# A change to a kernel

A Trainium2 kernel in Tile. Each change is traced through the code before it is run; then its result is given, and at the end why.

## The inputs

The reference program's inputs, by name, type and shape:

~~~text
x: float32 [4, 512, 256]
ctx_1024: float32 [4, 512, 256]
L0_attn_norm_w: float32 [2, 256]
L0_attn_in_proj_w: float32 [2, 1024, 256]
L0_attn_conv_w: float32 [2, 512, 4]
L0_attn_conv_b: float32 [2, 512]
L0_attn_x_proj_w: float32 [2, 48, 512]
L0_attn_dt_w: float32 [2, 512, 16]
L0_attn_dt_b: float32 [2, 512]
L0_attn_A_log: float32 [2, 512, 16]
L0_attn_Dp: float32 [2, 512]
L0_attn_out_w: float32 [2, 256, 512]
L0_xattn_Wq: float32 [256, 256]
L0_xattn_bq: float32 [256]
L0_xattn_Wk: float32 [256, 256]
L0_xattn_bk: float32 [256]
L0_xattn_Wv: float32 [256, 256]
L0_xattn_bv: float32 [256]
L0_xattn_Wo: float32 [256, 256]
L0_xattn_bo: float32 [256]
L0_ffn_Wg: float32 [256, 8]
L0_ffn_Wu: float32 [8, 256, 512]
L0_ffn_Wd: float32 [8, 512, 256]
L0_ffn_W1: float32 [256, 512]
L0_ffn_W2: float32 [512, 256]
~~~

## The kernel

This version passes the check below. Parts that the changes do not touch are left out, as marked.

~~~python
from contextlib import ExitStack
import numpy as np
import concourse.bass as bass
import concourse.tile as tile
from concourse import mybir
from concourse._compat import with_exitstack
from concourse.masks import make_identity
F32 = mybir.dt.float32
I32 = mybir.dt.int32
AF = mybir.ActivationFunctionType
ALU = mybir.AluOpType
AX = mybir.AxisListType
PSUM = bass.MemoryType.PSUM
P = 128
B, L, D = 4, 512, 256
KD = D // P
TB = L // P
NL = 2
EI = 512
NE = EI // P
NS = 16
RK = 16
DBC = RK + 2 * NS
KC = 4
PAD = KC - 1
BETA = 0.6
EPS = 1e-5
NH, HD = 16, 16
HS = 32
NG = NH * HS // P
QSCALE = 1.0 / float(np.sqrt(HD))
NX = 8
FF = 512
NF = FF // P
NTB = B * TB
TOP = 2
ROWS = B * L
NB = B * L * TOP // P + NX - 1
SPARE = NX
C_CW, C_CB, C_DTB, C_DP = 0, KC, KC + 1, KC + 2
NPC = KC + 3
NQ = 4
QP = P // NQ
SQ = NS // NQ
def blocks(ap):
    return ap.rearrange("(c p) f -> p c f", p=P)
@with_exitstack
# ... lines 48 to 73 left out
):
    nc = tc.nc
    const = ctx.enter_context(tc.tile_pool(name="const", bufs=1))
    small = ctx.enter_context(tc.tile_pool(name="small", bufs=4))
    xs = const.tile([P, B, TB, D], F32, name="xs")
    ident = const.tile([P, P], F32, name="ident")
    make_identity(nc, ident)
    neghalf = const.tile([P, TB], F32, name="neghalf")
    nc.vector.memset(neghalf, -0.5)
    def inv_sqrt(var):
        ve = small.tile([P, TB], F32, name="ve")
        nc.vector.tensor_scalar_add(ve, var, EPS)
        rstd = small.tile([P, TB], F32, name="rstd")
        nc.gpsimd.tensor_tensor(rstd, ve, neghalf, ALU.pow)
        return rstd
    def layernorm(dst, src):
        mv = small.tile([P, TB, 2], F32, name="mv")
        for t in range(TB):
            st = small.tile([P, nc.vector.BN_STATS_DIM], F32, name="st")
            nc.vector.bn_stats(st, src[:, t, :])
            nc.vector.bn_aggr(mv[:, t, :], st)
        rstd = inv_sqrt(mv[:, :, 1])
        for t in range(TB):
            nc.vector.tensor_scalar(
                dst[:, t, :], src[:, t, :], mv[:, t, 0:1], rstd[:, t : t + 1], ALU.subtract, ALU.mult
            )
    def transposed(psum, dst, src, evacuate):
        for k in range(KD):
            pt = psum.tile([P, L], F32, tag="mm", name="pt")
            for t in range(TB):
                nc.tensor.transpose(pt[:, t * P : (t + 1) * P], src[:, t, k * P : (k + 1) * P], ident)
            evacuate(dst[:, k, :], pt, k)
    def by_halves(dst, pt, k):
        if k % 2 == 0:
            nc.scalar.copy(dst, pt)
        else:
            nc.vector.tensor_copy(dst, pt)
    kept = ctx.enter_context(tc.tile_pool(name="kept", bufs=1, space=bass.MemoryType.DRAM))
    kept_k = [kept.tile([D, L], F32, name=f"kept_k{b}") for b in range(B)]
    kept_q = [kept.tile([D, L], F32, name=f"kept_q{b}") for b in range(B)]
    kept_v = [kept.tile([L, D], F32, name=f"kept_v{b}") for b in range(B)]
    rows_in = kept.tile([NX * ROWS + SPARE * P, D], F32, name="rows_in")
    def queries(b, bank, new, wqs, bqs):
        xn = new([P, TB, D], "xn")
        mv = small.tile([P, TB, 2], F32, name="mv")
        for t in range(TB):
            st = small.tile([P, nc.vector.BN_STATS_DIM], F32, name="st")
            nc.vector.bn_stats(st, xs[:, b, t, :])
            nc.vector.bn_aggr(mv[:, t, :], st)
            yield False
        low = small.tile([P, TB], F32, name="low")
        nc.vector.tensor_scalar_mul(low, mv[:, :, 0], -1.0)
        rstd = inv_sqrt(mv[:, :, 1])
        nc.gpsimd.tensor_tensor(low, low, rstd, ALU.mult)
        yield True
        for t in range(TB):
            nc.scalar.activation(
                xn[:, t, :], xs[:, b, t, :], AF.Identity, bias=low[:, t : t + 1], scale=rstd[:, t : t + 1]
            )
        yield True
        xnT = new([P, KD, L], "xnT")
        for k in range(KD):
            pt = bank("pt")
            for t in range(TB):
                nc.tensor.transpose(pt[:, t * P : (t + 1) * P], xn[:, t, k * P : (k + 1) * P], ident)
            yield True
            nc.scalar.copy(xnT[:, k, :], pt)
            yield False
        qs = new([P, KD, L], "qs")
        for m in range(KD):
            pq = bank("pq")
            for k in range(KD):
                nc.tensor.matmul(
                    pq, wqs[:, k, m * P : (m + 1) * P], xnT[:, k, :], start=(k == 0), stop=(k == KD - 1)
                )
            yield True
            nc.scalar.activation(qs[:, m, :], pq, AF.Identity, bias=bqs[:, m : m + 1], scale=QSCALE)
            yield False
        nc.sync.dma_start(blocks(kept_q[b]), qs)
        yield False
    with ExitStack() as ph:
        hold = ph.enter_context(tc.tile_pool(name="ssm_hold", bufs=1))
        wp = ph.enter_context(tc.tile_pool(name="ssm_w", bufs=1))
        wp2 = ph.enter_context(tc.tile_pool(name="ssm_w2", bufs=2))
        dram = ph.enter_context(tc.tile_pool(name="ssm_dram", bufs=2, space=bass.MemoryType.DRAM))
        pre1 = ph.enter_context(tc.tile_pool(name="ssm_pre1", bufs=1))
        pre2 = ph.enter_context(tc.tile_pool(name="ssm_pre2", bufs=2))
        pre3 = ph.enter_context(tc.tile_pool(name="ssm_pre3", bufs=3))
        pre4 = ph.enter_context(tc.tile_pool(name="ssm_pre4", bufs=4))
        ring2 = ph.enter_context(tc.tile_pool(name="ssm_ring2", bufs=2))
        ring3 = ph.enter_context(tc.tile_pool(name="ssm_ring3", bufs=3))
        ps_beta = ph.enter_context(tc.tile_pool(name="ssm_ps_beta", bufs=1, space=PSUM))
        ps_v = ph.enter_context(tc.tile_pool(name="ssm_ps_v", bufs=1, space=PSUM))
        ps_y = ph.enter_context(tc.tile_pool(name="ssm_ps_y", bufs=2, space=PSUM))
        ps = ph.enter_context(tc.tile_pool(name="ssm_ps", bufs=2, space=PSUM))
        ph.enter_context(tc.manual_schedule())
        joined = hold.tile([P, QP], F32, name="joined")
        for q in range(NQ):
            rows = slice(q * QP, (q + 1) * QP)
            nc.vector.tensor_copy(joined[rows], ident[rows, rows])
        beta = ps_beta.tile([P, 2, L], F32, name="beta")
        nc.vector.memset(beta, BETA)
        nc.vector.memset(beta[:, :, 0:1], 0.0)
        decays = [hold.tile([P, 2, L], F32, name=f"decay{i}") for i in range(4)]
        for dA in decays:
            nc.vector.memset(dA[:, :, 0:1], 0.0)
        xpads = [hold.tile([P, PAD + L], F32, name=f"xpad{i}") for i in range(2)]
        for t in xpads:
            nc.vector.memset(t[:, 0:PAD], 0.0)
        nothing = hold.tile([P, 2 * D], F32, name="nothing")
        nc.gpsimd.memset(nothing, 0.0)
        def emptied(r, step=8 * P):
            nc.sync.dma_start(
                rows_in[r : r + step, :].rearrange("(p j c) d -> p j (c d)", p=P, c=2),
                nothing.unsqueeze(1).to_broadcast([P, step // P // 2, 2 * D]),
            )
            return r + step
        def keys_values():
            wkv = ring2.tile([P, KD, 2 * D], F32, tag="h", name="wkv")
            nc.sync.dma_start(wkv[:, :, :D], blocks(wkT))
            nc.sync.dma_start(wkv[:, :, D:], blocks(wvT))
            bvs = ring2.tile([P, 2, L], F32, tag="h", name="bvs")
            nc.sync.dma_start(bvs[:, 0, :D], bv.partition_broadcast(P))
            bks = small.tile([P, KD], F32, name="bks")
            nc.sync.dma_start(bks, bk)
            for b in range(B):
                cT = ring3.tile([P, KD, L], F32, tag="m", name="cT")
                nc.sync.dma_start(cT, blocks(ctxT[b]))
                ks = ring3.tile([P, KD, L], F32, tag="hc", name="ks")
                for m in range(KD):
                    pk = ps_y.tile([P, L], F32, tag="y", name="pk")
                    for k in range(KD):
                        nc.tensor.matmul(
                            pk, wkv[:, k, m * P : (m + 1) * P], cT[:, k, :], start=(k == 0), stop=(k == KD - 1)
                        )
                    yield
                    nc.vector.tensor_scalar(ks[:, m, :], pk, bks[:, m : m + 1], None, ALU.add)
                nc.sync.dma_start(blocks(kept_k[b]), ks)
                vs = ring3.tile([P, TB, D], F32, tag="hc", name="vs")
                for t in range(0, TB, 2):
                    pv = ps_y.tile([P, 2, D], F32, tag="y", name="pv")
                    for i in range(2):
                        for k in range(KD):
                            nc.tensor.matmul(
                                pv[:, i, :],
                                cT[:, k, (t + i) * P : (t + i + 1) * P],
                                wkv[:, k, D:],
                                start=(k == 0),
                                stop=(k == KD - 1),
                            )
                    yield
                    nc.vector.tensor_tensor(
                        vs[:, t : t + 2, :], pv, bvs[:, :1, :D].to_broadcast([P, 2, D]), ALU.add
                    )
                nc.sync.dma_start(blocks(kept_v[b]), vs)
        weights = {}
        def load_weights(l):
            nw = wp.tile([P, KD], F32, name="nw")
            nc.sync.dma_start(nw, norm_w[l].rearrange("(k p) -> p k", p=P), allow_slow_non_contiguous=True)
            inw = [None, None]
            inw[0] = wp.tile([P, KD, EI], F32, name="inw0")
            nc.sync.dma_start(inw[0], blocks(in_wT[l])[:, :, :EI])
            chn = wp.tile([P, NE, NPC], F32, name="chn")
            nc.sync.dma_start(chn, blocks(chan[l]))
            xpw = wp.tile([P, NE, DBC], F32, name="xpw")
            nc.sync.dma_start(xpw, blocks(xp_wT[l]))
            dtw = wp.tile([RK, EI], F32, name="dtw")
            nc.sync.dma_start(dtw, dt_wT[l])
            outw = wp2.tile([P, NE, D], F32, name="outw")
            nc.sync.dma_start(outw, blocks(out_wT[l]))
            negA = wp2.tile([P, NE, NQ, SQ], F32, name="negA")
            nc.sync.dma_start(negA, a_log[l])
            nc.scalar.activation(negA, negA, AF.Exp)
            nc.vector.tensor_scalar_mul(negA, negA, -1.0)
            taps = wp.tile([P, NE, KC, P], F32, name="taps")
            diagD = wp2.tile([P, NE, P], F32, name="diagD")
            for e in range(NE):
                for k in range(KC):
                    nc.scalar.activation(taps[:, e, k, :], ident, AF.Copy, scale=chn[:, e, C_CW + k : C_CW + k + 1])
                nc.scalar.activation(diagD[:, e, :], ident, AF.Copy, scale=chn[:, e, C_DP : C_DP + 1])
            weights[l] = nw, inw, chn, xpw, dtw, outw, negA, taps, diagD
        made = {}
        stored = set()
        def bank(name):
            return ps.tile([P, L], F32, tag="mm", name=name)
        def inner(l, half, xnT, m):
            pp = bank("pp")
            for k in range(KD):
                nc.tensor.matmul(
                    pp,
                    weights[l][1][half][:, k, m * P : (m + 1) * P],
                    xnT[:, k, :],
                    start=(k == 0),
                    stop=(k == KD - 1),
                )
            return pp
        def prologue(l, b):
            if b == 0:
                load_weights(l)
            nw, inw, chn, xpw, dtw, outw, negA, taps, diagD = weights[l]
            cur = xs[:, b]
            if l == 0:
                xt = pre1.tile([P, TB, D], F32, tag="xn", name="xt")
                nc.sync.dma_start(xt, blocks(x[b]))
                mv = small.tile([P, TB, 2], F32, name="mv")
                for t in range(TB):
                    st = small.tile([P, nc.vector.BN_STATS_DIM], F32, name="st")
                    nc.vector.bn_stats(st, xt[:, t, :])
                    nc.vector.bn_aggr(mv[:, t, :], st)
                low = small.tile([P, TB], F32, name="low")
                nc.vector.tensor_scalar_mul(low, mv[:, :, 0], -1.0)
                rstd = inv_sqrt(mv[:, :, 1])
                nc.gpsimd.tensor_tensor(low, low, rstd, ALU.mult)
                yield
                for t in range(TB):
                    nc.scalar.activation(
                        cur[:, t, :], xt[:, t, :], AF.Identity, bias=low[:, t : t + 1], scale=rstd[:, t : t + 1]
                    )
            else:
                yield
            yield
            ssq = small.tile([P, TB], F32, name="ssq")
            xn = pre1.tile([P, TB, D], F32, tag="xn", name="xn")
            for t in range(TB):
                nc.scalar.activation(xn[:, t, :], cur[:, t, :], AF.Square, accum_out=ssq[:, t : t + 1])
            yield
            nc.vector.tensor_scalar_mul(ssq, ssq, 1.0 / D)
            rstd = inv_sqrt(ssq)
            yield
            for t in range(TB):
                nc.scalar.activation(xn[:, t, :], cur[:, t, :], AF.Copy, scale=rstd[:, t : t + 1])
            yield
            yield
            xnT = pre1.tile([P, KD, L], F32, name="xnT")
            pts = []
            for k in range(KD):
                pts.append(bank("pt"))
                for t in range(TB):
                    nc.tensor.transpose(pts[k][:, t * P : (t + 1) * P], xn[:, t, k * P : (k + 1) * P], ident)
            yield
            for k in range(KD):
                nc.scalar.activation(xnT[:, k, :], pts[k], AF.Copy, scale=nw[:, k : k + 1])
            xb = [pre3.tile([P, 2, L], F32, name="xb") for _ in range(2)]
            for i in range(2):
                pps = []
                for j in range(2):
                    pps.append(inner(l, 0, xnT, 2 * i + j))
                    yield
                    nc.scalar.copy(xpads[j][:, PAD:], pps[j])
                pcs = []
                for j in range(2):
                    pcs.append(bank("pc"))
                    for k in range(KC):
                        nc.tensor.matmul(
                            pcs[j],
                            taps[:, 2 * i + j, k, :],
                            xpads[j][:, k : k + L],
                            start=(k == 0),
                            stop=(k == KC - 1),
                        )
                    yield
                    e = 2 * i + j
                    nc.scalar.activation(xb[i][:, j, :], pcs[j], AF.Silu, bias=chn[:, e, C_CB : C_CB + 1])
            pd = bank("pd")
            for e in range(NE):
                nc.tensor.matmul(
                    pd[:DBC, :], xpw[:, e, :], xb[e // 2][:, e % 2, :], start=(e == 0), stop=(e == NE - 1)
                )
            yield
            dbc = pre2.tile([DBC, L], F32, name="dbc")
            nc.scalar.copy(dbc, pd[:DBC, :])
            rows = dram.tile([DBC, L], F32, name="rows")
            nc.sync.dma_start(rows, dbc)
            bc = []
            for name, first in (("Bs", RK), ("Cs", RK + NS)):
                t = pre2.tile([P, SQ, L], F32, name=name)
                for q in range(NQ):
                    r = first + q * SQ
                    nc.sync.dma_start(
                        t[q * QP : (q + 1) * QP], rows[r : r + SQ, :].partition_broadcast(QP)
                    )
                bc.append(t)
            wide = dram.tile([2, EI, L], F32, name="wide")
            made[l, b] = [None, xb, wide, bc, xnT]
            pas = {}
            def steps_of(i):
                for j in range(2):
                    e = 2 * i + j
                    pas[e] = bank("pa")
                    nc.tensor.matmul(pas[e], dtw[:, e * P : (e + 1) * P], dbc[:RK, :], start=True, stop=True)
            steps_of(0)
            yield
            for i in range(2):
                big = pre1.tile([P, 2, L], F32, name="big")
                u = pre1.tile([P, 2, L], F32, name="u")
# ... lines 369 to 376 left out
                w = pre1.tile([P, 2, L], F32, name="w")
                nc.scalar.activation(w, u, AF.Identity, bias=1.0)
                ln = pre1.tile([P, 2, L], F32, name="ln")
# ... lines 380 to 399 left out
        def gates(s):
            l, b = s
            z = [pre3.tile([P, 2, L], F32, name="z") for _ in range(2)]
            made[s][0] = z
            if b == 0:
                weights[l][1][1] = wp.tile([P, KD, EI], F32, name="inw1")
                nc.sync.dma_start(weights[l][1][1], blocks(in_wT[l])[:, :, EI:])
            for e in range(NE):
                pz = inner(l, 1, made[s][4], e)
                yield
                nc.scalar.activation(z[e // 2][:, e % 2, :], pz, AF.Silu)
        steps = [(l, b) for l in range(NL) for b in range(B)]
        pairs = [(s, e, q) for s in steps for e in range(NE) for q in (0, 2)]
        units = [(i, n) for i in range(len(pairs)) for n in range(SQ)]
        copies = {}
        def copied(i):
            s, e, q = pairs[i]
            wide = made[s][2]
            copies[i] = []
            for k, name in enumerate(("deltas", "dxs")):
                t = ring2.tile([P, 2, L], F32, name=name)
                src = wide[k, e * P + q * QP : e * P + (q + 2) * QP, :].rearrange("(a p) t -> p a t", a=2)
                for r in range(NQ):
                    nc.sync.dma_start(t[r * QP : (r + 1) * QP], src)
                copies[i].append(t)
        entering = {}
        def decayed(u):
            i, n = units[u]
            s, e, q = pairs[i]
            dA = decays[u % len(decays)]
            for j in range(2):
                nc.scalar.activation(
                    dA[:, j, 1:], copies[i][0][:, j, 1:], AF.Exp, scale=weights[s[0]][6][:, e, q + j, n : n + 1]
                )
        def driven(u):
            i, n = units[u]
            Bs = made[pairs[i][0]][3][0]
            m = ring3.tile([P, 2, L], F32, name="m")
            nc.gpsimd.tensor_tensor(m, copies[i][1], Bs[:, n, :].unsqueeze(1).to_broadcast([P, 2, L]), ALU.mult)
            entering[u] = m
        ys = {}
        projections = []
        def scanned(u):
            v = ps_v.tile([P, 2, L], F32, name="v")
# ... lines 444 to 451 left out
            h = ring2.tile([P, 2, L], F32, name="h")
# ... lines 453 to 461 left out
        def weighted(u, h):
            i, n = units[u]
            Cs = made[pairs[i][0]][3][1]
            hc = ring3.tile([P, 2, L], F32, name="hc")
            nc.gpsimd.tensor_tensor(hc, h, Cs[:, n, :].unsqueeze(1).to_broadcast([P, 2, L]), ALU.mult)
            return hc
        def summed(u, hc):
            i, n = units[u]
            s, e, q = pairs[i]
            if (s, e) not in ys:
                ys[s, e] = ps_y.tile([P, L], F32, name="y")
# ... lines 473 to 476 left out
            for j in range(2):
                nc.tensor.matmul(
                    ys[s, e][(q + j) * QP : (q + j + 1) * QP, :],
                    joined,
                    hc[:, j, :],
                    start=False,
                    stop=(n == SQ - 1),
                )
        def finished(s, e):
            l, b = s
            z = made[s][0]
            gated = z[e // 2][:, e % 2, :]
            nc.vector.tensor_tensor(gated, ys.pop((s, e)), gated, ALU.mult)
            if e < NE - 1:
                return
            made.pop(s)
            projections.append(projected(s, z))
        def projected(s, z):
            l, b = s
            outw = weights[l][5]
            if l == NL - 1:
                xt = pre1.tile([P, TB, D], F32, tag="xn", name="xt")
                nc.sync.dma_start(xt, blocks(x[b]))
            for t in range(0, TB, 2):
                po = ps.tile([P, 2, D], F32, tag="mm", name="po")
                for i in range(2):
                    for k in range(NE):
                        nc.tensor.matmul(
                            po[:, i, :],
                            z[k // 2][:, k % 2, (t + i) * P : (t + i + 1) * P],
                            outw[:, k, :],
                            start=(k == 0),
                            stop=(k == NE - 1),
                        )
                yield
                cur = xs[:, b, t : t + 2, :]
                nc.vector.tensor_tensor(cur, cur, po, ALU.add)
                if l == NL - 1:
                    nc.gpsimd.tensor_tensor(cur, cur, xt[:, t : t + 2, :], ALU.add)
            yield
        meanwhile = keys_values()
        for _ in prologue(*steps[0]):
            next(meanwhile, None)
        for _ in meanwhile:
            pass
        AHEAD = 2
        LEAD = 3
        copied(0)
        copied(1)
        background = iter(())
        for u in range(LEAD):
            decayed(u)
        for u in range(AHEAD):
            driven(u)
        before = None
        empty = 0
        def queried():
            wqs = wp.tile([P, KD, EI], F32, name="inw0")
            nc.sync.dma_start(wqs[:, :, :D], blocks(wqT))
            bqs = wp.tile([P, KD], F32, name="nw")
            nc.sync.dma_start(bqs, bq)
            nc.scalar.mul(bqs, bqs, QSCALE)
            where = {"xn": "big", "xnT": "u", "qs": "w"}
            for b in range(B - 1):
                for later in queries(
                    b, bank, lambda shape, name: pre1.tile(shape, F32, tag=where[name], name=name), wqs, bqs
                ):
                    if later:
                        yield
        for u, (i, n) in enumerate(units):
            s, e, q = pairs[i]
            if u % 13 == 12 and empty < NX * ROWS + SPARE * P:
                empty = emptied(empty)
            if n == 0 and (e, q) == (0, 0):
                for _ in background:
                    pass
                k = steps.index(s)
                foreground = gates(s)
                background = prologue(*steps[k + 1]) if k + 1 < len(steps) else queried()
                slot = 0
            if u + LEAD < len(units):
                i2, n2 = units[u + LEAD]
                if n2 == 0 and i2 + 1 < len(pairs):
                    while pairs[i2 + 1] not in stored:
                        next(background)
                    copied(i2 + 1)
                decayed(u + LEAD)
            if u + AHEAD < len(units):
                driven(u + AHEAD)
            h = scanned(u)
            if n == 1 and q == 0 and u > SQ:
                finished(*pairs[i - 1][:2])
            if projections:
                if next(projections[0], s) is s:
                    projections.pop()
            elif slot > 1 and foreground is not None:
                if next(foreground, s) is s:
                    foreground = None
            if slot > 0 and (slot <= 6 or foreground is None):
                next(background, None)
            slot += 1
            hc = weighted(u, h)
            if before is not None:
                summed(*before)
            before = u, hc
        for _ in background:
            pass
        summed(*before)
        finished(*pairs[-1][:2])
        for _ in projections.pop():
            pass
    route = ctx.enter_context(tc.tile_pool(name="route", bufs=1))
    route2 = ctx.enter_context(tc.tile_pool(name="route2", bufs=2))
    dram = ctx.enter_context(tc.tile_pool(name="tables", bufs=1, space=bass.MemoryType.DRAM))
    wgs = route.tile([P, KD, NX], F32, name="wgs")
    nc.sync.dma_start(wgs, blocks(wg))
    ties_to = route.tile([P, NX, NX], F32, name="ties_to")
    nc.gpsimd.memset(ties_to, 1.0)
    nc.gpsimd.affine_select(
        out=ties_to,
        in_=ties_to,
# ... lines 598 to 603 left out
    every = route.tile([P, P], F32, name="every")
    nc.gpsimd.memset(every, 1.0)
    lower = route.tile([P, P], F32, name="lower")
    nc.gpsimd.affine_select(
        out=lower,
        in_=every,
# ... lines 610 to 615 left out
    region = route.tile([P, NX], F32, name="region")
    nc.gpsimd.iota(region, pattern=[[ROWS, NX]], base=1, channel_multiplier=0, allow_small_or_imprecise_dtypes=True)
    chain = route.tile([P, NX, TB], F32, name="chain")
    nc.gpsimd.memset(chain, 1.0)
    nc.gpsimd.memset(chain[:, :, 0:1], 0.0)
    xnTs = [route.tile([P, KD, L], F32, name=f"xnT{b}") for b in range(B)]
    sel = route.tile([P, B, TB, NX], F32, name="sel")
    rank = route.tile([P, B, TB, NX], F32, name="rank")
    place = route.tile([P, B, TB, NX], F32, name="place")
    portion = route.tile([P, B, TB, 2], F32, name="portion")
    counts = [route.tile([P, NX], F32, name=f"counts{b}") for b in range(B + 1)]
    nc.vector.memset(counts[0], 0.0)
    unit_row = route.tile([P, 1], F32, name="unit_row")
    nc.vector.tensor_reduce(
        unit_row, ident.rearrange("p (j r) -> p j r", r=HS)[:, :, HD : HD + 1].rearrange("p j o -> p o j"), AX.X, ALU.add
    )
    def chained(*steps):
        for s in steps:
            yield from s
    def routed(b, bank):
        one = [P, TB, NX]
        two = [P, TB, NX, NX]
        xn = route2.tile([P, TB, D], F32, name="xn")
        mv = small.tile([P, TB, 2], F32, name="mv")
        for t in range(TB):
            st = small.tile([P, nc.vector.BN_STATS_DIM], F32, name="st")
            nc.vector.bn_stats(st, xs[:, b, t, :])
            nc.vector.bn_aggr(mv[:, t, :], st)
            yield False
        rstd = inv_sqrt(mv[:, :, 1])
        yield False
        for t in range(TB):
            nc.vector.tensor_scalar(
                xn[:, t, :], xs[:, b, t, :], mv[:, t, 0:1], rstd[:, t : t + 1], ALU.subtract, ALU.mult
            )
            if t % 2 == 1:
                yield False
        for k in range(KD):
            pt = bank("pt")
            for t in range(TB):
                nc.tensor.transpose(pt[:, t * P : (t + 1) * P], xn[:, t, k * P : (k + 1) * P], ident)
            yield True
            by_halves(xnTs[b][:, k, :], pt, k)
            yield False
        pg = bank("pg")
        for t in range(TB):
            for k in range(KD):
# ... lines 663 to 668 left out
                )
        yield True
        logits = pg[:, : TB * NX].rearrange("p (t e) -> p t e", e=NX)
        stat = small.tile([P, TB], F32, name="stat")
        prob = small.tile(one, F32, name="prob")
# ... lines 674 to 682 left out
        ahead = route2.tile(two, F32, name="ahead")
        ties = route2.tile(two, F32, name="ties")
# ... lines 685 to 701 left out
        tot = small.tile([P, NX, TB], F32, name="tot")
        nc.vector.tensor_copy(tot, pc[:, n : 2 * n].rearrange("p (t e) -> p e t", e=NX))
        run = small.tile([P, NX, TB], F32, name="run")
# ... lines 705 to 725 left out
        pl = small.tile([P, 2, TB], F32, name="pl")
# ... lines 727 to 729 left out
        at = small.tile([P, 2, TB], I32, name="at")
# ... lines 731 to 741 left out
        share = small.tile(one, F32, name="share")
# ... lines 743 to 746 left out
        hit = small.tile(one, F32, name="hit")
        for c in range(2):
# ... lines 749 to 751 left out
            yield False
    def together(*steps):
        steps = list(steps)
        while steps:
            for s in list(steps):
                if next(s, steps) is steps:
                    steps.remove(s)
    att_act = ctx.enter_context(tc.tile_pool(name="att_act", bufs=2))
    att_w = ctx.enter_context(tc.tile_pool(name="att_w", bufs=1))
    wo = att_w.tile([P, KD, D], F32, name="wo")
    nc.sync.dma_start(wo, blocks(woT))
    bos = att_w.tile([P, D], F32, name="bos")
    nc.sync.dma_start(bos, bo.partition_broadcast(P))
    def projected(b, un, bank, ts=range(TB)):
        for t in ts:
# ... lines 767 to 772 left out
            rec = small.tile([P, NH], F32, name="rec")
            nc.vector.reciprocal(rec, heads[:, :, HD])
            on = att_act.tile([P, NH, HD], F32, name="on")
# ... lines 776 to 782 left out
            oT = att_act.tile([P, KD, P], F32, name="oT")
# ... lines 784 to 791 left out
    with ExitStack() as ph:
        wp = ph.enter_context(tc.tile_pool(name="att_hold", bufs=1))
        ring = ph.enter_context(tc.tile_pool(name="att_ring", bufs=2))
        exps = ph.enter_context(tc.tile_pool(name="att_exp", bufs=5))
        ps = ph.enter_context(tc.tile_pool(name="att_ps", bufs=3, space=PSUM))
        ps_o = ph.enter_context(tc.tile_pool(name="att_ps_o", bufs=1, space=PSUM))
        ph.enter_context(tc.manual_schedule())
        qpads, kpads, vpads, tops = [], [], [], []
        for i in range(2):
            q = wp.tile([P, NG, L], F32, name=f"qpad{i}")
            nc.gpsimd.memset(q, 0.0)
            qpads.append(q)
            k = wp.tile([P, NG, L], F32, name=f"kpad{i}")
# ... lines 805 to 808 left out
        for i in range(2):
            t = wp.tile([P, TB, P], F32, name=f"tops{i}")
            nc.vector.memset(t, 0.0)
            tops.append(t)
            v = wp.tile([P, TB, NH, HS], F32, name=f"vpad{i}")
# ... lines 814 to 816 left out
        wqs = wp.tile([P, KD, D], F32, name="wqs")
        nc.sync.dma_start(wqs, blocks(wqT))
        bqs = wp.tile([P, KD], F32, name="bqs")
        nc.sync.dma_start(bqs, bq)
        nc.scalar.mul(bqs, bqs, QSCALE)
        def fetched(b):
            k, q = kpads[b % 2], qpads[b % 2]
            for dst, src in ((k, kept_k[b]), (q, kept_q[b])):
                rows = src.rearrange("(g j r) t -> j r g t", j=P // HS, r=HD)
                for j in range(P // HS):
                    nc.sync.dma_start(dst[j * HS : j * HS + HD], rows[j])
            v = ring.tile([P, TB, NH, HD], F32, tag="wide", name="v")
            nc.sync.dma_start(v.rearrange("p t h d -> p t (h d)"), blocks(kept_v[b]))
            nc.gpsimd.tensor_copy(vpads[b % 2][:, :, :, :HD], v)
            nc.gpsimd.tensor_tensor(
                xs[:, b], xs[:, b], bos.unsqueeze(1).to_broadcast([P, TB, D]), ALU.add
            )
        def bank(name):
            return ps_o.tile([P, L], F32, tag="mm", name=name)
        LEAD = 10
        lowered = {}
        def flipped(u):
            b, g = divmod(u, NG)
            pt = bank("pt")
            for t in range(TB):
                nc.tensor.transpose(pt[:, t * P : (t + 1) * P], tops[u % 2][:, t, :], ident)
            yield True
            q = ring.tile([P, L], F32, name="q")
            nc.vector.tensor_tensor(q, qpads[b % 2][:, g, :], pt, ALU.add)
            lowered[u] = q
            yield False
        def values(u, kb, o, at):
            b, g = divmod(u, NG)
            for j in range(4):
                nc.tensor.matmul(
                    o[j * HS : (j + 1) * HS, :],
                    vpads[b % 2][:, kb, 4 * g + j, :],
                    at[j // 2][:, j % 2, :],
                    start=(kb == 0),
                    stop=(kb == TB - 1),
                )
        fetched(0)
        held = None
        between = queries(B - 1, bank, lambda shape, name: ring.tile(shape, F32, tag="wide", name=name), wqs, bqs)
        un, outs, at = {}, {}, {}
        n = B * NG * 8
        for s in range(-LEAD, n + 2):
# ... lines 864 to 866 left out
            if k == 2 and g == 0 and 0 <= b < B:
                un[b] = att_act.tile([P, NG, L], F32, name="un")
# ... lines 869 to 877 left out
            if here:
                sT = ps.tile([P, 2, L], F32, tag="pair", name="sT")
# ... lines 880 to 883 left out
            if ahead:
# ... lines 885 to 887 left out
                sc = ps.tile([P, 2, L], F32, tag="pair", name="sc")
# ... lines 889 to 902 left out
            if here:
                a = exps.tile([P, 2, L], F32, name="at")
# ... lines 905 to 911 left out
            if k % 2 == 1:
                u3, k3 = divmod(s - 3, 8)
                if u3 >= 0:
                    if k3 == 0:
                        outs[u3] = ps_o.tile([P, L], F32, tag="o", name="o")
# ... lines 917 to 920 left out
        for _ in between:
            pass
    with ExitStack() as ph:
        hold = ph.enter_context(tc.tile_pool(name="ffn_hold", bufs=1))
        act2 = ph.enter_context(tc.tile_pool(name="ffn_act2", bufs=2))
        act6 = ph.enter_context(tc.tile_pool(name="ffn_act6", bufs=6))
        ps = ph.enter_context(tc.tile_pool(name="ffn_ps", bufs=2, space=PSUM))
        ph.enter_context(tc.manual_schedule())
        up = hold.tile([P, KD, FF], F32, name="up")
        nc.sync.dma_start(up, blocks(w1))
        dn = hold.tile([P, NF, D], F32, name="dn")
        nc.sync.dma_start(dn, blocks(w2))
        wus = hold.tile([P, KD, NX * FF], F32, name="wus")
        wds = hold.tile([P, NF, NX * D], F32, name="wds")
# ... lines 935 to 937 left out
        rows_out = dram.tile([NB * P, D], F32, name="rows_out")
        def shared(b):
            hT = act2.tile([P, NF, L], F32, name="hT")
            for f in range(NF):
                pu = ps.tile([P, L], F32, tag="up", name="pu")
# ... lines 943 to 952 left out
            for t in range(TB):
                pw = ps.tile([P, L], F32, tag="down", name="pw")
# ... lines 955 to 965 left out
        def placed():
            wide = [P, NX, NTB]
            full = hold.tile([P, NTB], F32, name="full")
# ... lines 969 to 971 left out
            nth = hold.tile([P, NB], F32, name="nth")
            nc.gpsimd.iota(nth, pattern=[[1, NB]], base=0, channel_multiplier=0, allow_small_or_imprecise_dtypes=True)
            own = hold.tile([P, NB], F32, name="own")
            nc.gpsimd.iota(own, pattern=[[0, NB]], base=0, channel_multiplier=1, allow_small_or_imprecise_dtypes=True)
            begun = hold.tile(wide, F32, name="begun")
# ... lines 977 to 979 left out
            nblk = hold.tile([P, NX], F32, name="nblk")
            nc.vector.tensor_reduce(nblk, begun, AX.X, ALU.add)
            last = hold.tile([P, NX], F32, name="last")
            nc.vector.tensor_tensor_scan(last, every[:, :NX], nblk, 0.0, ALU.mult, ALU.add)
            past = hold.tile([P, NB, NX], F32, name="past")
# ... lines 985 to 990 left out
            whose = hold.tile([P, NB], F32, name="whose")
            nc.vector.tensor_reduce(whose, past, AX.X, ALU.add)
            which = hold.tile([1, NB], I32, name="which")
            nc.vector.tensor_scalar(which, whose[0:1], float(NX - 1), None, ALU.min)
            nc.vector.tensor_tensor(past, past, nblk.unsqueeze(1).to_broadcast([P, NB, NX]), ALU.mult)
            done = hold.tile([P, NB], F32, name="done")
# ... lines 997 to 999 left out
            source = hold.tile([P, NB], I32, name="source")
            nc.vector.scalar_tensor_tensor(source, whose, float(ROWS), done, ALU.mult, ALU.add)
            return which, source, last, nblk
        def found(last, nblk):
            base = hold.tile([P, NX], F32, name="base")
# ... lines 1005 to 1010 left out
            pl = hold.tile([P, 2, NTB], F32, name="pl")
# ... lines 1012 to 1014 left out
            at = hold.tile([P, 2, NTB], I32, name="at")
# ... lines 1016 to 1018 left out
        def bank(name):
            return ps.tile([P, L], F32, tag=next(turns), name=name)
# ... lines 1021 to 1026 left out
        def fetch(i):
            got[i] = act6.tile([P, D], F32, name="xg")
            nc.gpsimd.indirect_dma_start(
                got[i],
                None,
                rows_in,
                bass.IndirectOffsetOnAxis(source[:, i : i + 1], 0),
                bounds_check=NX * ROWS + SPARE * P - 1,
            )
        def turn(i):
            xg = got.pop(i)
            pt = ps.tile([P, L], F32, tag="turn", name="pt")
            for k in range(KD):
                nc.tensor.transpose(pt[:, k * P : (k + 1) * P], xg[:, k * P : (k + 1) * P], ident)
            turned[i] = act2.tile([P, D], F32, name="xgT")
            nc.vector.tensor_copy(turned[i], pt[:, :D])
        def rise(i):
            experts[i] = nc.tensor.value_load(which[0:1, i : i + 1], min_val=0, max_val=NX - 1)
            xgT = turned.pop(i)
            pu = ps.tile([P, L], F32, tag="up", name="pu")
# ... lines 1047 to 1054 left out
            risen[i] = act2.tile([P, FF], F32, name="h")
            nc.scalar.activation(risen[i], pu, AF.Gelu)
        def flip(i):
            h = risen.pop(i)
            pf = ps.tile([P, L], F32, tag="flip", name="pf")
            for f in range(NF):
                nc.tensor.transpose(pf[:, f * P : (f + 1) * P], h[:, f * P : (f + 1) * P], ident)
            flipped[i] = act2.tile([P, FF], F32, name="hgT")
            nc.vector.tensor_copy(flipped[i], pf)
        def fall(i):
            hgT = flipped.pop(i)
            e = experts.pop(i)
            pw = ps.tile([P, L], F32, tag="down", name="pw")
# ... lines 1068 to 1075 left out
            yg = act2.tile([P, D], F32, name="yg")
# ... lines 1077 to 1081 left out
        at = found(last, nblk)
# ... lines 1083 to 1089 left out
        for b in range(B):
            for t in range(TB):
                xt = xs[:, b, t, :]
                for c in range(2):
                    i = b * TB + t
                    yt = act6.tile([P, D], F32, name=f"yt{c}")
# ... lines 1096 to 1141 left out
def kernel(**inputs):
# ... lines 1143 to 1146 left out
    for name, a in _arranged({k: np.asarray(v) for k, v in inputs.items()}).items():
        a = np.ascontiguousarray(a)
        arrays[f"in_{name}_dram"] = a
        args.append(nc.dram_tensor(f"in_{name}_dram", a.shape, mybir.dt.from_np(a.dtype), kind="ExternalInput").ap())
    args.append(nc.dram_tensor("out_0_dram", (B, L, D), F32, kind="ExternalOutput").ap())
# ... lines 1152 to 1156 left out
~~~

## The check

Each version is built for the chip and then run in the instruction-level simulator with its race detector on. The run must end, and the outputs must be finite and agree with the reference within bounds. A version can fail by a data race, a semaphore race, a deadlock, NaN or inf, wrong values, a read of memory that it has not written, or a refusal by the build. The simulator fills memory that was never written with NaN and refuses most reads of bytes that still belong to an earlier tile. Tile gives a tile its slot at its first write; tiles of one tag take their slots in the order in which the code first writes them, while other ready work may be reordered; a deadlock over slots is found when the kernel is built.

## Change 1, to the kernel above

~~~diff
--- before.py
+++ after.py
@@ -151,6 +151,9 @@
             yield False
         nc.sync.dma_start(blocks(kept_q[b]), qs)
         yield False
+    def chained(*steps):
+        for s in steps:
+            yield from s
     with ExitStack() as ph:
         hold = ph.enter_context(tc.tile_pool(name="ssm_hold", bufs=1))
         wp = ph.enter_context(tc.tile_pool(name="ssm_w", bufs=1))
@@ -188,44 +191,6 @@
                 nothing.unsqueeze(1).to_broadcast([P, step // P // 2, 2 * D]),
             )
             return r + step
-        def keys_values():
-            wkv = ring2.tile([P, KD, 2 * D], F32, tag="h", name="wkv")
-            nc.sync.dma_start(wkv[:, :, :D], blocks(wkT))
-            nc.sync.dma_start(wkv[:, :, D:], blocks(wvT))
-            bvs = ring2.tile([P, 2, L], F32, tag="h", name="bvs")
-            nc.sync.dma_start(bvs[:, 0, :D], bv.partition_broadcast(P))
-            bks = small.tile([P, KD], F32, name="bks")
-            nc.sync.dma_start(bks, bk)
-            for b in range(B):
-                cT = ring3.tile([P, KD, L], F32, tag="m", name="cT")
-                nc.sync.dma_start(cT, blocks(ctxT[b]))
-                ks = ring3.tile([P, KD, L], F32, tag="hc", name="ks")
-                for m in range(KD):
-                    pk = ps_y.tile([P, L], F32, tag="y", name="pk")
-                    for k in range(KD):
-                        nc.tensor.matmul(
-                            pk, wkv[:, k, m * P : (m + 1) * P], cT[:, k, :], start=(k == 0), stop=(k == KD - 1)
-                        )
-                    yield
-                    nc.vector.tensor_scalar(ks[:, m, :], pk, bks[:, m : m + 1], None, ALU.add)
-                nc.sync.dma_start(blocks(kept_k[b]), ks)
-                vs = ring3.tile([P, TB, D], F32, tag="hc", name="vs")
-                for t in range(0, TB, 2):
-                    pv = ps_y.tile([P, 2, D], F32, tag="y", name="pv")
-                    for i in range(2):
-                        for k in range(KD):
-                            nc.tensor.matmul(
-                                pv[:, i, :],
-                                cT[:, k, (t + i) * P : (t + i + 1) * P],
-                                wkv[:, k, D:],
-                                start=(k == 0),
-                                stop=(k == KD - 1),
-                            )
-                    yield
-                    nc.vector.tensor_tensor(
-                        vs[:, t : t + 2, :], pv, bvs[:, :1, :D].to_broadcast([P, 2, D]), ALU.add
-                    )
-                nc.sync.dma_start(blocks(kept_v[b]), vs)
         weights = {}
         def load_weights(l):
             nw = wp.tile([P, KD], F32, name="nw")
@@ -239,19 +204,26 @@
             nc.sync.dma_start(xpw, blocks(xp_wT[l]))
             dtw = wp.tile([RK, EI], F32, name="dtw")
             nc.sync.dma_start(dtw, dt_wT[l])
+            negA = wp2.tile([P, NE, NQ, SQ], F32, name="negA")
+            nc.sync.dma_start(negA, a_log[l])
             outw = wp2.tile([P, NE, D], F32, name="outw")
             nc.sync.dma_start(outw, blocks(out_wT[l]))
-            negA = wp2.tile([P, NE, NQ, SQ], F32, name="negA")
-            nc.sync.dma_start(negA, a_log[l])
             nc.scalar.activation(negA, negA, AF.Exp)
             nc.vector.tensor_scalar_mul(negA, negA, -1.0)
             taps = wp.tile([P, NE, KC, P], F32, name="taps")
             diagD = wp2.tile([P, NE, P], F32, name="diagD")
+            weights[l] = nw, inw, chn, xpw, dtw, outw, negA, taps, diagD
+        def diagonals(l):
+            chn, taps, diagD = weights[l][2], *weights[l][7:]
+            def scaled(dst, column):
+                if l == 0:
+                    nc.gpsimd.tensor_scalar(dst, ident, column, None, ALU.mult)
+                else:
+                    nc.scalar.activation(dst, ident, AF.Copy, scale=column)
             for e in range(NE):
                 for k in range(KC):
-                    nc.scalar.activation(taps[:, e, k, :], ident, AF.Copy, scale=chn[:, e, C_CW + k : C_CW + k + 1])
-                nc.scalar.activation(diagD[:, e, :], ident, AF.Copy, scale=chn[:, e, C_DP : C_DP + 1])
-            weights[l] = nw, inw, chn, xpw, dtw, outw, negA, taps, diagD
+                    scaled(taps[:, e, k, :], chn[:, e, C_CW + k : C_CW + k + 1])
+                scaled(diagD[:, e, :], chn[:, e, C_DP : C_DP + 1])
         made = {}
         stored = set()
         def bank(name):
@@ -268,13 +240,14 @@
                 )
             return pp
         def prologue(l, b):
-            if b == 0:
-                load_weights(l)
-            nw, inw, chn, xpw, dtw, outw, negA, taps, diagD = weights[l]
             cur = xs[:, b]
             if l == 0:
                 xt = pre1.tile([P, TB, D], F32, tag="xn", name="xt")
                 nc.sync.dma_start(xt, blocks(x[b]))
+            if b == 0:
+                load_weights(l)
+            nw, inw, chn, xpw, dtw, outw, negA, taps, diagD = weights[l]
+            if l == 0:
                 mv = small.tile([P, TB, 2], F32, name="mv")
                 for t in range(TB):
                     st = small.tile([P, nc.vector.BN_STATS_DIM], F32, name="st")
@@ -283,27 +256,43 @@
                 low = small.tile([P, TB], F32, name="low")
                 nc.vector.tensor_scalar_mul(low, mv[:, :, 0], -1.0)
                 rstd = inv_sqrt(mv[:, :, 1])
+                rms = small.tile([P, TB], F32, name="rms")
+                nc.gpsimd.tensor_tensor(rms, rstd, rstd, ALU.mult)
+                nc.gpsimd.tensor_tensor(rms, rms, mv[:, :, 1], ALU.mult)
+                nc.gpsimd.tensor_scalar(rms, rms, EPS, None, ALU.add)
+                nc.gpsimd.tensor_tensor(rms, rms, neghalf, ALU.pow)
                 nc.gpsimd.tensor_tensor(low, low, rstd, ALU.mult)
-                yield
+                both = small.tile([P, TB, 2], F32, name="both")
+                nc.gpsimd.tensor_tensor(both[:, :, 0], rstd, rms, ALU.mult)
+                nc.gpsimd.tensor_tensor(both[:, :, 1], low, rms, ALU.mult)
+                yield
+                if b == 0:
+                    diagonals(l)
+                xn = pre1.tile([P, TB, D], F32, tag="big", name="xn")
                 for t in range(TB):
                     nc.scalar.activation(
-                        cur[:, t, :], xt[:, t, :], AF.Identity, bias=low[:, t : t + 1], scale=rstd[:, t : t + 1]
+                        xn[:, t, :], xt[:, t, :], AF.Identity, bias=both[:, t, 1:2], scale=both[:, t, 0:1]
                     )
+                yield
+                for _ in range(4 if b > 0 else 0):
+                    yield
             else:
-                yield
-            yield
-            ssq = small.tile([P, TB], F32, name="ssq")
-            xn = pre1.tile([P, TB, D], F32, tag="xn", name="xn")
-            for t in range(TB):
-                nc.scalar.activation(xn[:, t, :], cur[:, t, :], AF.Square, accum_out=ssq[:, t : t + 1])
-            yield
-            nc.vector.tensor_scalar_mul(ssq, ssq, 1.0 / D)
-            rstd = inv_sqrt(ssq)
-            yield
-            for t in range(TB):
-                nc.scalar.activation(xn[:, t, :], cur[:, t, :], AF.Copy, scale=rstd[:, t : t + 1])
-            yield
-            yield
+                if b == 0:
+                    diagonals(l)
+                yield
+                yield
+                ssq = small.tile([P, TB], F32, name="ssq")
+                xn = pre1.tile([P, TB, D], F32, tag="xn", name="xn")
+                for t in range(TB):
+                    nc.scalar.activation(xn[:, t, :], cur[:, t, :], AF.Square, accum_out=ssq[:, t : t + 1])
+                yield
+                nc.vector.tensor_scalar_mul(ssq, ssq, 1.0 / D)
+                rstd = inv_sqrt(ssq)
+                yield
+                for t in range(TB):
+                    nc.scalar.activation(xn[:, t, :], cur[:, t, :], AF.Copy, scale=rstd[:, t : t + 1])
+                yield
+                yield
             xnT = pre1.tile([P, KD, L], F32, name="xnT")
             pts = []
             for k in range(KD):
@@ -313,6 +302,11 @@
             yield
             for k in range(KD):
                 nc.scalar.activation(xnT[:, k, :], pts[k], AF.Copy, scale=nw[:, k : k + 1])
+            if l == 0:
+                for t in range(TB):
+                    nc.scalar.activation(
+                        cur[:, t, :], xt[:, t, :], AF.Identity, bias=low[:, t : t + 1], scale=rstd[:, t : t + 1]
+                    )
             xb = [pre3.tile([P, 2, L], F32, name="xb") for _ in range(2)]
             for i in range(2):
                 pps = []
@@ -514,45 +508,92 @@
                 if l == NL - 1:
                     nc.gpsimd.tensor_tensor(cur, cur, xt[:, t : t + 2, :], ALU.add)
             yield
-        meanwhile = keys_values()
-        for _ in prologue(*steps[0]):
-            next(meanwhile, None)
-        for _ in meanwhile:
-            pass
+        background = prologue(*steps[0])
+        while pairs[1] not in stored:
+            next(background)
         AHEAD = 2
         LEAD = 3
         copied(0)
         copied(1)
-        background = iter(())
         for u in range(LEAD):
             decayed(u)
         for u in range(AHEAD):
             driven(u)
         before = None
         empty = 0
-        def queried():
-            wqs = wp.tile([P, KD, EI], F32, name="inw0")
-            nc.sync.dma_start(wqs[:, :, :D], blocks(wqT))
+        def kept_from():
+            wqk = wp.tile([P, KD, EI], F32, name="inw0")
+            nc.sync.dma_start(wqk[:, :, :D], blocks(wqT))
+            nc.sync.dma_start(wqk[:, :, D:], blocks(wkT))
             bqs = wp.tile([P, KD], F32, name="nw")
             nc.sync.dma_start(bqs, bq)
             nc.scalar.mul(bqs, bqs, QSCALE)
+            bks = small.tile([P, KD], F32, name="bks")
+            nc.sync.dma_start(bks, bk)
+            room = wp.tile([P, NE, KC, P], F32, name="taps").rearrange("p e k q -> p (e k q)")
+            wv = room[:, : KD * D].rearrange("p (k d) -> p k d", k=KD)
+            nc.sync.dma_start(wv, blocks(wvT))
+            vs = room[:, 2 * D : 6 * D].rearrange("p (t d) -> p t d", t=TB)
+            bvs = room[:1, 6 * D : 7 * D]
+            nc.sync.dma_start(bvs, bv.unsqueeze(0))
+            ones = room[:1, 7 * D : 7 * D + P]
+            nc.vector.memset(ones, 1.0)
             where = {"xn": "big", "xnT": "u", "qs": "w"}
-            for b in range(B - 1):
-                for later in queries(
-                    b, bank, lambda shape, name: pre1.tile(shape, F32, tag=where[name], name=name), wqs, bqs
-                ):
-                    if later:
-                        yield
+            for b in range(B):
+                cT = pre1.tile([P, KD, L], F32, tag="ln", name="cT")
+                nc.sync.dma_start(cT, blocks(ctxT[b]))
+                if b < B - 1:
+                    for later in queries(
+                        b, bank, lambda shape, name: pre1.tile(shape, F32, tag=where[name], name=name), wqk, bqs
+                    ):
+                        if later:
+                            yield
+                else:
+                    yield
+                ks = pre1.tile([P, KD, L], F32, tag="xnT", name="ks")
+                for m in range(KD):
+                    pk = bank("pk")
+                    for k in range(KD):
+                        nc.tensor.matmul(
+                            pk,
+                            wqk[:, k, D + m * P : D + (m + 1) * P],
+                            cT[:, k, :],
+                            start=(k == 0),
+                            stop=(k == KD - 1),
+                        )
+                    yield
+                    nc.scalar.activation(ks[:, m, :], pk, AF.Identity, bias=bks[:, m : m + 1])
+                nc.sync.dma_start(blocks(kept_k[b]), ks)
+                for t in range(0, TB, 2):
+                    pv = ps.tile([P, 2, D], F32, tag="mm", name="pv")
+                    for i in range(2):
+                        for k in range(KD):
+                            nc.tensor.matmul(
+                                pv[:, i, :],
+                                cT[:, k, (t + i) * P : (t + i + 1) * P],
+                                wv[:, k, :],
+                                start=(k == 0),
+                                stop=False,
+                            )
+                        nc.tensor.matmul(pv[:, i, :], ones, bvs, start=False, stop=True)
+                    yield
+                    nc.scalar.copy(vs[:, t : t + 2, :], pv)
+                nc.sync.dma_start(blocks(kept_v[b]), vs)
         for u, (i, n) in enumerate(units):
             s, e, q = pairs[i]
             if u % 13 == 12 and empty < NX * ROWS + SPARE * P:
                 empty = emptied(empty)
             if n == 0 and (e, q) == (0, 0):
-                for _ in background:
-                    pass
                 k = steps.index(s)
+                if k == 0:
+                    for _ in range(2):
+                        next(background)
+                    background = chained(background, prologue(*steps[1]))
+                else:
+                    for _ in background:
+                        pass
+                    background = prologue(*steps[k + 1]) if k + 1 < len(steps) else kept_from()
                 foreground = gates(s)
-                background = prologue(*steps[k + 1]) if k + 1 < len(steps) else queried()
                 slot = 0
             if u + LEAD < len(units):
                 i2, n2 = units[u + LEAD]
@@ -629,9 +670,6 @@
     nc.vector.tensor_reduce(
         unit_row, ident.rearrange("p (j r) -> p j r", r=HS)[:, :, HD : HD + 1].rearrange("p j o -> p o j"), AX.X, ALU.add
     )
-    def chained(*steps):
-        for s in steps:
-            yield from s
     def routed(b, bank):
         one = [P, TB, NX]
         two = [P, TB, NX, NX]
~~~

### Trace

1. Hunks in order.
 - `chained` moves above the first phase.
 - `keys_values` goes, with its uses of ring2 `h`, ring3 `m`/`hc` and ps_y `y`.
 - `load_weights` loads `negA` before `outw`. The scaled identities move to `diagonals(l)`, on gpsimd for layer 0.
 - `prologue`: the `xt` DMA comes before the weights. For l == 0 the two norms are merged through new small tags `rms` and `both`; `xn` takes pre1 tag `big`; `cur` is written after `xnT`.
 - The driver starts after `pairs[1]` is stored and chains the first two prologues.
 - `queried` becomes `kept_from`, using wp `inw0`, `nw`, `taps`, pre1 `ln`, `xnT` and ps `mm`.

2. Names. `chained` is defined at function level before its first use, and the attention code still finds it. In `diagonals`, `weights[l][2], *weights[l][7:]` on a 9-tuple gives chn, taps, diagD. The tuple is now stored before taps and diagD are written. Their first writes come in `diagonals`, after the first yield for l=0 and at prologue entry for l=1. The convolution reads taps much later in the same generator, so the bytes exist.

3. Is the gpsimd `tensor_scalar(dst, ident, column, None, ALU.mult)` legal? All operands are SBUF fp32 and the column is [P, 1] per partition. No PSUM operand reaches gpsimd, so nothing is broken there.

4. Merged norm. cur = (x − mean)·rstd has zero mean and mean square var·rstd². The code forms `rms = (rstd² · var + EPS)^-0.5`, then both0 = rstd·rms and both1 = low·rms, with low = −mean·rstd. `low` is multiplied by rstd before both1 is taken. Thus xn = cur·rms, which is what Square/accumulate with 1/D gave. The values agree up to rounding.

5. Lifetimes in l == 0. `xt` (pre1 `xn`, one slot) stays live until `cur` is written. Does another tile of tag `xn` come in between? `projected` takes one only if `l == NL - 1`, and `xn` itself is now tag `big`. That `xn` is last read by the transposes, before `big` of the same prologue is written; the previous prologue's `big` precedes it in the chain. `low` and `rstd` have four slots and one use per prologue here. No slot is asked for by an earlier instruction than its release needs.

6. `cur` is written before the convolution, while `projected` adds to `xs[:, b]` after that step's units. `prologue(1, 0)` runs in step (0,3), long after `projected((0,0))`. The order of writes to xs holds.

7. Yield counts. For b > 0, l = 0: 1 + 1 + 4, then the transposes' yield is number 7, as in the old code (6, then transposes). The loop gives the background slots 1..6 and then pauses while `foreground` lives. So two `pt` banks are still taken only after gates ends, and `xnT` is written on next 8. The padding is consistent.

8. Step 0. `while pairs[1] not in stored` runs prologue 0 partly; then two `next(background)`. Could these raise StopIteration, or leave two `pa` banks held while gates asks for `pz`? The yields and `stored` additions of the i loop are in the omitted lines of `prologue`. What shows is that i = 1 still has its whole pass after pairs[1] of i = 0. Another `next` comes at slot 1, while gates first runs at slot 2, so at least three advances separate the store from the first `pz`. The printed lines give no cycle, but the omitted part keeps a residual risk.

9. Gates (0,0) reads xnT at slots 2, 3, 4 and 5. Prologue 1 writes its xnT on its 8th next, at slot 8 or later even if prologue 0 had nothing left. `xb` has three slots: prologue 1's second `xb` is written about its 15th next, slot 15 or later, and the e=1 units of step 0 begin at u=8, their first `summed` at u=9. The `while` that could force prologue 1 wants pairs[8] at u=25, after all of that. `z` for e=0 is written by slot 3 and used by `finished` at u=9.

10. The `wide` reads of `copied(0)` and `copied(1)` follow the stores of those pairs, and later rows are written by e = 2, 3. These are DRAM tile accesses, which Tile orders. `made[s]` was filled before the i loop.

11. `kept_from` starts at step (1,3), after `for _ in background: pass`. Layer 1's inw0, nw and taps have had their last reads by then; gates uses only `inw1`. The taps tile is 4·4·128 = 2048 floats: wv 0..512, vs 512..1536, bvs 1536..1792, ones 1792..1920. It fits and nothing overlaps. bvs and ones use partition 0 only, and the matmul reads just `[:1]`, with every byte written.

12. `ks` takes tag `xnT`, whose tile gates (1,3) still reads. `finished` of (1,2) makes a projection at slot 1; `projected` takes slots 1..4; gates takes 5..9, its last matmul at slot 8. The background makes six nexts by slot 6, which are exactly the six true yields of `queries`. The seventh, at slot 9, issues pk; `ks` is written after that. The reads of xnT come first, closed by `slot <= 6 or foreground is None`.

13. pv bank. Group i=0 runs start, add, bias with `stop=True`; then i=1 starts. The Trainium skill's PSUM page says a first matmul clears bits of the whole bank but keeps data, so pv[:, 0] survives. `ones`ᵀ·`bvs` is [128, 256] with K=1 and adds bv to each row. Each `mm` tile is 512 fp32, one bank.

14. The `vs` region is reused per b: the next `scalar.copy` must follow the DMA to `kept_v[b]`, which Tile orders from the overlap. `cT` (tag `ln`) of b+1 waits for the last pv matmul of b, issued before it. `wqk[:, k, D + m*P ...]` covers columns 256..511, loaded from wkT; queries reads 0..255. All four batches of kept_k and kept_v are written, since the generator is drained; batch 3's queries remain in attention.

15. Space: new small tags add a few hundred bytes per partition at most; everything else reuses tags of equal size (4 KiB or 8 KiB). PSUM stays 2+2+2+2 = 8 banks.

16. Weighing: no fault follows from the printed lines. The riskiest new access is `ks` in the xnT slot beside gates (1,3), closed by the slot count in step 12. The remaining doubt is the bank and yield pattern of the omitted prologue lines at step 0, where a deadlock would be the likeliest form. The forecast is a pass.

Verdict before the run: it passes the check (chance of passing: 77 in 100).

### Result

The version passed the check. It also gave the right result on a Trainium2 chip.

## Why change 1 passed

A near version deadlocked:

~~~text
DeadlockException: Deadlock detected!
Tile xnT_1180 (needed by I-1203, InstActivation from kernel.py::302) is waiting for a slot of tag 'xnT' (without tag= or offset=, a tile's tag is its name) of pool 'ssm_pre1' (bufs=1); all of that tag's slots are held by xnT_537.
Tile hc_1268 (needed by I-1269, InstTensorTensor from kernel.py::458) is waiting for a slot of tag 'hc' (without tag= or offset=, a tile's tag is its name) of pool 'ssm_ring3' (bufs=3); all of that tag's slots are held by hc_1191, hc_1214, hc_1245.
[cut]
~~~

From that version to this one:

~~~diff
--- before.py
+++ after.py
@@ -275,4 +275,6 @@
                     )
                 yield
+                for _ in range(4 if b > 0 else 0):
+                    yield
             else:
                 if b == 0:
~~~

The easy place to break is `xnT`: one slot in `ssm_pre1`, filled by the next prologue while `gates` still reads the current tile. Merging the norms removed yields from the layer 0 path.

Without `for _ in range(4 if b > 0 else 0):`, that path has two yields before the transposes, so they are issued on next 3 and the `xnT` activation on next 4. In steps after the first, `projected` takes slots 1 to 4 and the gate matmuls go out at slots 5 to 8. The activation at slot 4 therefore precedes all the gate matmuls, the last reads that must free its slot. The gates need an `mm` bank, but both hold the new `pt` tiles, which that same waiting activation empties. `tc.manual_schedule()` keeps ScalarE's instructions in the written order, so later Silus cannot pass it.

The message shows the slot wait: `xnT_1180` waits on `xnT_537`. The wait for a bank is read from the code. The `hc` line likely follows, since next 4 also issues the first `pp` matmul, which reads the new `xnT`, and the `summed` matmuls that free `hc` are issued after it on the same engine. Likely `xnT_1180` is the tile of prologue (0, 2); the message does not say.

With four more yields the transposes fall on next 7. The condition `slot <= 6 or foreground is None` holds that back to slot 9, after the last gate matmul. The rule comes from the code and the message: with one slot, and the written order kept by `tc.manual_schedule()`, the old tile's last reads must not wait, directly or through banks and queues, for the new tile's first write.

The trace in hindsight. The forecast was right. Step 7 decided it: it counted 1 + 1 + 4 yields, put the transposes on next 7 and the `xnT` write on next 8, and tied both to the end of `gates`. Step 12 supplied the slots, with `projected` at 1 to 4 and the gate matmuls at 5 to 8, though it applied them to `ks`. Step 16 named `ks` the riskiest; the near run failed on the padding instead.



Steps 8 and 10 rested on left-out lines of `prologue`: the pulls left at step 0 and the stores into `wide`. The pass settles the doubt about a build deadlock or an early StopIteration at step 0, and the chip run gave right values.

To carry over. When a change shortens a generator interleaved by yields with another, recount on which pull it first writes each single-slot tile, and check that the other generator's last read of the old tile is issued before it, also in steps where a third generator delays that reader.
